# A change to a kernel

A Trainium2 kernel in raw Bass. Each change is traced through the code before it is run; then its result is given, and at the end why.

## The inputs

From the reference program:

~~~python
kernel_name = 'mk_seq_postln_d4_jaxref_r8_5e3ff8'
~~~

The reference program's inputs, by name, type and shape:

~~~text
L0_attn_hidden_states: float32 [1, 1024, 512]
L0_attn_up_w: float32 [128, 512]
L0_attn_gate_w: float32 [128, 512]
L0_attn_local_point: float32 [128]
L0_attn_local_approx_output: float32 [512, 128]
L0_attn_fuse_weight: float32 [512, 128, 6]
L0_attn_discount_factor: float32 [6]
L0_attn_ffn_gate_w: float32 [1248, 512]
L0_attn_ffn_up_w: float32 [1248, 512]
L0_attn_ffn_down_w: float32 [512, 1248]
L0_ffn_W_org: float32 [512, 512]
L0_ffn_lora_down: float32 [8, 512, 64]
L0_ffn_lora_up: float32 [8, 64, 512]
L0_ffn_lora_keys: float32 [8, 128]
L0_ffn_Wq: float32 [128, 512]
L1_attn_weight_qkv: float32 [6144, 512]
L1_attn_weight_proj: float32 [512, 4096]
L1_ffn_gate_w: int32 [512, 1792]
L1_ffn_gate_z: int32 [4, 1792]
L1_ffn_gate_s: float32 [4, 1792]
L1_ffn_up_w: int32 [512, 1792]
L1_ffn_up_z: int32 [4, 1792]
L1_ffn_up_s: float32 [4, 1792]
L1_ffn_down_w: int32 [1792, 512]
L1_ffn_down_z: int32 [14, 512]
L1_ffn_down_s: float32 [14, 512]
L2_attn_Win: float32 [64, 512]
L2_attn_bin: float32 [64]
L2_attn_ln1_w: float32 [4, 64]
L2_attn_ln1_b: float32 [4, 64]
L2_attn_phz_re: float32 [4, 64]
L2_attn_phz_im: float32 [4, 64]
L2_attn_lc_re: float32 [4, 64]
L2_attn_lc_im: float32 [4, 64]
L2_attn_sc_lin: float32 [4, 64]
L2_attn_ln2_w: float32 [4, 64]
L2_attn_ln2_b: float32 [4, 64]
L2_attn_W1: float32 [4, 256, 64]
L2_attn_b1: float32 [4, 256]
L2_attn_W2: float32 [4, 64, 256]
L2_attn_b2: float32 [4, 64]
L2_attn_lnl_w: float32 [64]
L2_attn_lnl_b: float32 [64]
L2_attn_Wout: float32 [512, 64]
L2_attn_bout: float32 [512]
L2_ffn_W_base: float32 [512, 512]
L2_ffn_b_base: float32 [512]
L2_ffn_A: float32 [64, 512]
L2_ffn_B: float32 [512, 64]
L2_ffn_WL: float32 [64, 512]
L2_ffn_WR: float32 [512, 64]
L3_attn_wq_w: float32 [512, 512]
L3_attn_wq_b: float32 [512]
L3_attn_wk_w: float32 [16, 512]
L3_attn_wk_b: float32 [16]
L3_attn_wv_w: float32 [16, 512]
L3_attn_wv_b: float32 [16]
L3_attn_wo_w: float32 [512, 512]
L3_attn_wo_b: float32 [512]
L3_ffn_w_gate: int32 [1376, 512]
L3_ffn_w_up: int32 [1376, 512]
L3_ffn_w_down: int32 [512, 1376]
L3_ffn_scale_gate: float32 []
L3_ffn_scale_up: float32 []
L3_ffn_scale_down: float32 []
~~~

## The kernel

This version passes the check below. Parts that the changes do not touch are left out, as marked.

~~~python
from contextlib import ExitStack
import numpy as np
import concourse.bass as bass
from concourse import mybir
F32 = mybir.dt.float32
F32R = mybir.dt.float32r
BF16 = mybir.dt.bfloat16
I32 = mybir.dt.int32
ALU = mybir.AluOpType
ACT = mybir.ActivationFunctionType
AX = mybir.AxisListType
P = 128
TOK = 1024
DIM = 512
NT = TOK // P
KC = DIM // P
HALF = 512
# ... lines 18 to 20 left out
class Chip:
    def __init__(self, nc, ctx):
        self.nc, self.ctx = nc, ctx
        self.x_tok = self.sb("x_tok", [P, NT, DIM], F32)
        self.x_feat = self.sb("x_feat", [P, KC, TOK], F32)
# ... lines 26 to 30 left out
        self.tail_sems = [self.sem(n) for n in Tail.NAMES]
# ... lines 32 to 34 left out
        self.ffn_base["loaded"] = [0, 0]
        self.tails = self.ln_count = 0
        psum = ctx.enter_context(nc.psum_tensor("psum", [P, 8, 512], F32))
        self.bank = [psum[:, i, :] for i in range(8)]
    def sb(self, name, shape, dt, ctx=None):
        return (ctx or self.ctx).enter_context(self.nc.sbuf_tensor(name, shape, dt))
    def sem(self, name):
        return self.ctx.enter_context(self.nc.semaphore(name))
class Tail:
    NAMES = ("out_ready", "out_taken", "ln_step", "var_ready", "std_ready", "normed", "transposed", "feat_ready")
    def __init__(self, chip, out_bank, tr_bank, last=False):
        self.c, self.out_bank, self.tr_bank, self.last = chip, out_bank, tr_bank, last
        (self.out_ready, self.out_taken, self.ln_step, self.var_ready, self.std_ready, self.normed,
         self.transposed, self.feat_ready) = chip.tail_sems
        self.base = NT * chip.tails
        chip.tails += 1
    def dve(self, dve, t, bias=None):
        c, nc = self.c, self.c.nc
        row = c.x_tok[:, t, :]
        def step(ins):
            c.ln_count += 1
            ins.then_inc(self.ln_step, 1)
            dve.wait_ge(self.ln_step, c.ln_count)
        dve.wait_ge(self.out_ready, self.base + t + 1)
        if bias is None:
            nc.vector.tensor_tensor(row, row, self.out_bank[t % 2][:, :], ALU.add).then_inc(self.out_taken, 1)
            dve.wait_ge(self.out_taken, self.base + t + 1)
        else:
            nc.vector.tensor_tensor(row, row, self.out_bank[t % 2][:, :], ALU.add).then_inc(self.out_taken, 1)
            dve.wait_ge(self.out_taken, self.base + t + 1)
            step(nc.vector.tensor_tensor(row, row, bias[:, :], ALU.add))
        step(nc.vector.bn_stats(c.stats[:, t, :], row))
        nc.vector.bn_aggr(c.mean_var[:, t, :], c.stats[:, t, :]).then_inc(self.var_ready, 1)
        dve.wait_ge(self.std_ready, self.base + t + 1)
        step(nc.vector.reciprocal(c.rstd[:, t:t + 1], c.std[:, t:t + 1]))
        nc.vector.tensor_scalar(row, row, c.mean_var[:, t, 0:1], c.rstd[:, t:t + 1],
                                ALU.subtract, ALU.mult).then_inc(self.normed, 1)
# ... lines 72 to 76 left out
    def act_copy(self, act, t):
# ... lines 78 to 80 left out
        nc.scalar.copy(c.x_feat[:, :, t * P:(t + 1) * P], src).then_inc(self.feat_ready, 1)
    def act(self, act):
        for t in range(NT):
            self.act_std(act, t)
            if t and not self.last:
                self.act_copy(act, t - 1)
        if not self.last:
            self.act_copy(act, NT - 1)
            act.wait_ge(self.feat_ready, self.base + NT)
    def pe(self, pe, t):
        c, nc = self.c, self.c.nc
# ... lines 92 to 98 stand in the diff
                                      c.x_tok[:, t, k * P:(k + 1) * P], c.ident[:, :])
        ins.then_inc(self.transposed, 1)
def each_tile(eng, tiles, body):
    body(0, 0, True)
    body(1, 1, True)
    if tiles >= 4:
        with eng.Fori(1, tiles // 2) as i:
            body(2 * i, 0, False)
# ... lines 107 to 122 stand in the diff
            nc.gpsimd.memset(c.ident[:, :], 0.0).then_inc(zeroed, 1)
            pool.wait_ge(zeroed, 1)
            nc.gpsimd.affine_select(out=c.ident[:, :], in_=c.ident[:, :], compare_op=ALU.not_equal, fill=1.0,
                                    base=0, pattern=[[-1, P]], channel_multiplier=1).then_inc(ready, 1)
# ... lines 127 to 133 stand in the diff
    width = up_width + (DIM if quantised else 0)
    per = -(-tiles // 2)
    groups = (range(0, per), range(per, tiles))
    with ExitStack() as own:
        def sb(n, shape, dt, scope=own):
            return c.sb(f"{name}_{n}", shape, dt, scope)
        def sem(n):
            return c.sem(f"{name}_{n}")
        w_down = sb("w_down", [P, tiles, DIM], F32)
        hidden = sb("hidden", [P, tiles, TOK], F32)
        with ExitStack() as up_stage:
# ... lines 145 to 148 left out
            if zeros is not None:
                z_int = sb("z_int", [P, width], I32, up_stage)
                s_all = sb("s_all", [P, width], F32, up_stage)
            if scale is not None:
                sc = sb("sc", [P, 3], F32, up_stage)
            gate = sb("gate", [P, HALF], F32, up_stage)
        wd = sb("wd", [P, 2, tiles, DIM], F32R)
        part_h = sb("part_h", [P, 2, 2, per, P], F32R)
        g_bank, u_bank = c.bank[0:2], c.bank[2:4]
        tail = Tail(c, c.bank[4:6], c.bank[6:8], last is not None)
        base = c.ffn_base
        (x_hi, x_lo, w_hi, w_lo, gate_done, up_done, gated, product, wd_hi, wd_lo, h_hi, h_lo, h_used,
         dequantised) = c.ffn_sems
        loaded = c.ffn_loaded
        if not quantised:
            down_loaded = sem("down_loaded")
        if zeros is not None:
            zs_loaded, centred = sem("zs_loaded"), sem("centred")
        if scale is not None:
            scale_loaded = sem("scale_loaded")
        if last is not None:
            stored = sem("stored")
        def split_h(engine, t, g, part):
            src = hidden[:, groups[g].start:groups[g].stop, t * P:(t + 1) * P]
            n, u = len(groups[g]), 2 * t + g
            if part == 0:
                if t and g == 0:
                    engine.wait_ge(h_used, base["h_used"] + t)
                elif t:
# ... lines 178 to 187 left out
                else:
                    engine.wait_ge(wd_hi, base["wd_hi"] + f + 1)
                    nc.vector.tensor_tensor(wd[:, 1, f, :], w_down[:, f, :], wd[:, 0, f, :].bitcast(F32),
                                            ALU.subtract).then_inc(wd_lo, 1)
# ... lines 192 to 197 stand in the diff
                def load(f, slot, first):
                    if not first:
                        sp.wait_ge(w_lo, base["w_lo"] + f - 1)
                    sp.dma_start(w_int[:, slot, :], weights[f]).then_inc(loaded[slot], 16)
                    if zeros is not None:
                        if not (first and slot == 0):
                            sp.wait_ge(dequantised, base["dequantised"] + f)
                        sp.dma_start(z_int[:, :], zeros[f].partition_broadcast(P)).then_inc(zs_loaded, 16)
                        sp.dma_start(s_all[:, :], scales[f].partition_broadcast(P)).then_inc(zs_loaded, 16)
                    if first and slot == 1 and extra_loads is not None:
                        extra_loads(sp)
                    if first and slot == 1 and not quantised:
                        sp.dma_start(w_down[:, :, :], down).then_inc(down_loaded, 16)
                each_tile(sp, tiles, load)
                if last is not None:
                    for t in range(NT):
                        sp.wait_ge(tail.normed, tail.base + t + 1)
                        sp.dma_start(last[t], c.x_tok[:, t, :]).then_inc(stored, 16)
                    sp.wait_ge(stored, 16 * NT)
            @block.tensor
            def _(pe):
                if extra_pe is not None:
                    extra_pe[0](pe)
                def gate_and_up(f, slot, first):
                    pe.wait_ge(w_lo, base["w_lo"] + f + 1)
                    for half in range(2):
# ... lines 224 to 227 left out
                        for which, bank, done in ((0, g_bank, gate_done), (1, u_bank, up_done)):
                            for k in range(KC):
                                at = (which * KC + k) * P
                                for n, (w_part, x_part) in enumerate(PASSES):
                                    ins = nc.tensor.matmul(bank[half][:, :], w_up[:, slot, w_part, at:at + P],
                                                           x[:, x_part, k, half * HALF:(half + 1) * HALF],
# ... lines 234 to 236 left out
                for t in range(NT):
                    if t >= 2:
                        pe.wait_ge(tail.out_taken, tail.base + t - 1)
                    if extra_pe is not None:
                        extra_pe[1](pe, t, tail.out_bank[t % 2])
                    for g in range(2):
                        pe.wait_ge(h_lo, base["h_lo"] + 2 * t + g + 1)
                        for f in groups[g]:
                            if t == 0:
                                pe.wait_ge(wd_lo, base["wd_lo"] + f + 1)
                            for n, (h_part, w_part) in enumerate(PASSES):
                                ins = nc.tensor.matmul(tail.out_bank[t % 2][:, :],
                                                       part_h[:, g, h_part, f - groups[g].start, :],
                                                       wd[:, w_part, f, :],
                                                       start=f == 0 and n == 0 and extra_pe is None,
                                                       stop=f == tiles - 1 and n == 2)
                        ins.then_inc(h_used if g == 0 else tail.out_ready, 1)
                        if g == 0 and t:
                            tail.pe(pe, t - 1)
                tail.pe(pe, NT - 1)
            @block.scalar
# ... lines 258 to 263 stand in the diff
                        act.wait_ge(dequantised, base["dequantised"] + f + 1)
                    else:
                        act.wait_ge(loaded[slot], base["loaded"][slot] + 8 * (f - slot) + 16)
                    if not first:
# ... lines 268 to 280 left out
                if extra_act is not None:
                    extra_act(act)
# ... lines 283 to 300 left out
                if not tail.last:
                    tail.act_copy(act, NT - 1)
                    act.wait_ge(tail.feat_ready, tail.base + NT)
            @block.vector
            def _(dve):
                if scale is not None:
                    dve.wait_ge(scale_loaded, 16 * len(scale))
                def split_w_up(f, slot, first):
                    if zeros is not None:
                        dve.wait_ge(loaded[slot], base["loaded"][slot] + 8 * (f - slot) + 16)
# ... lines 311 to 318 left out
                    elif quantised:
                        dve.wait_ge(loaded[slot], base["loaded"][slot] + 8 * (f - slot) + 16)
                        for i in range(2):
                            at = slice(i * KC * P, (i + 1) * KC * P)
# ... lines 323 to 329 left out
                def multiply(f):
                    for half in range(2):
                        dve.wait_ge(gated, base["gated"] + 2 * f + half + 1)
                        dve.wait_ge(up_done, base["up_done"] + 2 * f + half + 1)
                        nc.vector.tensor_tensor(hidden[:, f, half * HALF:(half + 1) * HALF], gate[:, :],
# ... lines 335 to 339 left out
                for half in range(2):
                    dve.wait_ge(x_hi, base["x_hi"] + half + 1)
                    cols = slice(half * HALF, (half + 1) * HALF)
                    nc.vector.tensor_tensor(x[:, 1, :, cols], c.x_feat[:, :, cols], x[:, 0, :, cols].bitcast(F32),
                                            ALU.subtract).then_inc(x_lo, 1)
                split_w_up(1, 1, True)
                if extra_dve is not None:
                    extra_dve(dve)
# ... lines 348 to 365 left out
    for slot in range(2):
        base["loaded"][slot] += 16 * len(range(slot, tiles, 2))
def gradient_ffn(c, a):
    nc = c.nc
    G, GRAD_ORDER_MIN, THD = 6, 4, 2.5
    tiles = a["L0_w"].shape[0]
    with ExitStack() as own:
        def sb(n, shape):
            return c.sb(f"series_{n}", shape, F32, own)
        with ExitStack() as before_terms:
            w_proj = c.sb("series_w_proj", [P, 2, KC, P], F32, before_terms)
        terms = sb("terms", [P, G + 1, TOK])
        w_fuse = sb("w_fuse", [P, G + 1, DIM])
        delta, keep = sb("delta", [P, TOK]), sb("keep", [P, TOK])
        point, disc = sb("point", [P, 1]), sb("disc", [P, G])
        diff, ratio = sb("diff", [P, G]), sb("ratio", [P, G])
# ... lines 382 to 397 stand in the diff
                                               start=k == 0, stop=k == KC - 1)
            ins.then_inc(projected, 1)
        def series(pe, t, bank):
            if t == 0:
                pe.wait_ge(fuse_loaded, 16)
                pe.wait_ge(step, G + 5)
            for m in range(G + 1):
                nc.tensor.matmul(bank[:, :], terms[:, m, t * P:(t + 1) * P], w_fuse[:, m, :],
# ... lines 406 to 409 left out
        def make_terms(dve):
            count = 0
            def then(ins):
                nonlocal count
                count += 1
                ins.then_inc(step, 1)
                dve.wait_ge(step, count)
# ... lines 417 to 420 left out
            for half in range(2):
                cols = slice(half * HALF, (half + 1) * HALF)
                nc.vector.tensor_copy(terms[:, 0, cols], c.bank[4 + half][:, :])
                then(nc.vector.tensor_scalar(delta[:, cols], c.bank[6 + half][:, :], point[:, 0:1], None,
                                             ALU.subtract))
            then(nc.vector.tensor_scalar(keep[:, :], delta[:, :], THD, None, ALU.is_le))
            then(nc.vector.scalar_tensor_tensor(keep[:, :], delta[:, :], -THD, keep[:, :], ALU.is_ge, ALU.mult))
            dve.wait_ge(ratio_ready, 1)
            for m in range(1, G + 1):
                then(nc.vector.scalar_tensor_tensor(terms[:, m, :], terms[:, m - 1, :], ratio[:, m - 1:m],
# ... lines 431 to 450 stand in the diff
        def sem(n):
            return c.sem(f"lora_{n}")
        w_org, w_eff = sb("w_org", [P, KC, DIM]), sb("w_eff", [P, KC, DIM])
        down, up, up_c = sb("down", [P, RC, DIM]), sb("up", [P, RC, DIM]), sb("up_c", [P, RC, DIM])
        wq, keys = sb("wq", [P, KC, K]), sb("keys", [P, E])
        mean, q, q_wide = sb("mean", [P, KC]), sb("q", [P, 1]), sb("q_wide", [P, P])
# ... lines 457 to 463 stand in the diff
        delta_ready, eff_ready, step = sem("delta"), sem("eff"), sem("step")
        with nc.Block() as block:
            @block.sync
            def _(sp):
                sp.dma_start(wq[:, :, :], a["L0_wq"]).then_inc(q_loaded, 16)
                sp.dma_start(keys[:, :], a["L0_keys"]).then_inc(q_loaded, 16)
# ... lines 470 to 478 stand in the diff
                pe.wait_ge(mean_ready, 1)
                for k in range(KC):
                    ins = nc.tensor.matmul(c.bank[0][:, 0:1], wq[:, k, :], mean[:, k:k + 1],
                                           start=k == 0, stop=k == KC - 1)
                ins.then_inc(q_ready, 1)
                pe.wait_ge(wide_ready, 1)
                nc.tensor.matmul(c.bank[1][:, 0:E], q_wide[:, :], keys[:, :], start=True, stop=True)\
                    .then_inc(scores_ready, 1)
                pe.wait_ge(w_loaded, 48)
                pe.wait_ge(coeff_ready, 1)
                for i in range(KC):
                    for r in range(RC):
                        ins = nc.tensor.matmul(c.bank[i][:, :], down[:, r, i * P:(i + 1) * P], up_c[:, r, :],
                                               start=r == 0, stop=r == RC - 1)
                    ins.then_inc(delta_ready, 1)
                pe.wait_ge(eff_ready, KC)
                for t in range(NT):
# ... lines 496 to 508 stand in the diff
                def then(ins):
                    nonlocal count
                    count += 1
                    ins.then_inc(step, 1)
                    dve.wait_ge(step, count)
                then(nc.vector.tensor_reduce(mean[:, :], c.x_feat[:, :, :], AX.X, ALU.add))
                nc.vector.tensor_scalar(mean[:, :], mean[:, :], 1.0 / TOK, None, ALU.mult).then_inc(mean_ready, 1)
                dve.wait_ge(q_ready, 1)
                then(nc.vector.tensor_copy(q[:, :], c.bank[0][:, 0:1]))
# ... lines 518 to 520 left out
                then(nc.vector.tensor_reduce(top[:, :], c.bank[1][:, 0:E], AX.X, ALU.max))
                nc.vector.tensor_scalar(neg[:, :], top[:, :], -(K ** -0.5), None, ALU.mult).then_inc(top_ready, 1)
                dve.wait_ge(e_ready, 1)
                then(nc.vector.tensor_reduce(total[:, :], e[:, :], AX.X, ALU.add))
# ... lines 525 to 527 left out
                for r in range(RC):
                    for h in range(P // R):
                        rows, expert = slice(h * R, (h + 1) * R), r * (P // R) + h
                        ins = nc.vector.tensor_scalar(up_c[rows, r, :], up[rows, r, :],
                                                      coeff[rows, expert:expert + 1], None, ALU.mult)
                ins.then_inc(coeff_ready, 1)
                for i in range(KC):
                    dve.wait_ge(delta_ready, i + 1)
                    nc.vector.tensor_tensor(w_eff[:, i, :], w_org[:, i, :], c.bank[i][:, :], ALU.add)\
# ... lines 537 to 600 stand in the diff
    with ExitStack() as own:
        def sb(n, shape):
            return c.sb(f"two_{n}", shape, F32, own)
        def sem(n):
            return c.sem(f"two_{n}")
        base, w_eff, bias = sb("base", [P, KC, DIM]), sb("w_eff", [P, KC, DIM]), sb("bias", [P, DIM])
        low, high = sb("low", [R, 2, DIM]), sb("high", [R, 2, DIM])
        low_sum, high_sum = sb("low_sum", [R, DIM]), sb("high_sum", [R, DIM])
        tail = Tail(c, c.bank[4:6], c.bank[6:8])
        loaded, summed, delta_ready, eff_ready = sem("loaded"), sem("summed"), sem("delta"), sem("eff")
        base_loaded = sem("base_loaded")
        with nc.Block() as block:
            @block.sync
            def _(sp):
                sp.dma_start(low[:, :, :], a["L2_low"]).then_inc(loaded, 16)
                sp.dma_start(high[:, :, :], a["L2_high"]).then_inc(loaded, 16)
                sp.dma_start(base[:, :, :], a["L2_base"]).then_inc(base_loaded, 16)
                sp.dma_start(bias[:, :], a["L2_bias"].partition_broadcast(P)).then_inc(base_loaded, 16)
            @block.tensor
            def _(pe):
                pe.wait_ge(summed, 2)
                for i in range(KC):
                    nc.tensor.matmul(c.bank[i][:, :], low_sum[:, i * P:(i + 1) * P], high_sum[:, :],
                                     start=True, stop=True).then_inc(delta_ready, 1)
                pe.wait_ge(eff_ready, KC)
                for t in range(NT):
                    product_tiles(c, pe, tail, w_eff, t)
                    if t:
                        tail.pe(pe, t - 1)
                tail.pe(pe, NT - 1)
            @block.scalar
            def _(act):
                tail.act(act)
            @block.vector
            def _(dve):
                dve.wait_ge(loaded, 32)
                for pair, total in ((low, low_sum), (high, high_sum)):
                    nc.vector.tensor_tensor(total[:, :], pair[:, 0, :], pair[:, 1, :], ALU.add).then_inc(summed, 1)
                dve.wait_ge(base_loaded, 32)
                for i in range(KC):
                    dve.wait_ge(delta_ready, i + 1)
                    nc.vector.scalar_tensor_tensor(w_eff[:, i, :], c.bank[i][:, :], SCALING, base[:, i, :],
                                                   ALU.mult, ALU.add).then_inc(eff_ready, 1)
                for t in range(NT):
                    tail.dve(dve, t, bias)
C_DIM, C_DEPTH, C_FF = 64, 4, 256
class Rotation:
    LEVELS = 10
    def __init__(self, c, own):
# ... lines 650 to 654 left out
        self.other = c.sb("rot_other", [P, C_DEPTH, TOK // 2], F32, own)
        self.tmp = c.sb("rot_tmp", [P, C_DEPTH, TOK // 2], F32, own)
        self.par = c.sb("rot_par", [P, 4, C_DEPTH], F32, own)
        self.turn = c.sb("rot_turn", [P, self.LEVELS, 2, C_DEPTH], F32, own)
        self.small = c.sb("rot_small", [P, 8, C_DEPTH], F32, own)
        self.sign = c.sb("rot_sign", [P, 1], F32, own)
        self.loaded, self.step = c.sem("rot_loaded"), c.sem("rot_step")
# ... lines 662 to 664 left out
    def load(self, sp, a):
        sp.dma_start(self.par[:, :, :], a["L2_par"]).then_inc(self.loaded, 16)
    def act(self, act):
        nc, small = self.c.nc, self.small
        act.wait_ge(self.size_ready, 1)
        nc.scalar.activation(small[:, 5, :], small[:, 4, :], ACT.Sqrt).then_inc(self.root_ready, 1)
        act.wait_ge(self.size_ready, 2)
        nc.scalar.activation(self.decay[:, :], small[:, 6, :], ACT.Tanh).then_inc(self.decay_ready, 1)
    def dve(self, dve):
# ... lines 674 to 682 left out
        dve.wait_ge(self.loaded, 16)
# ... lines 684 to 687 left out
        then(tt(length, big, zero, ALU.add))
# ... lines 689 to 694 left out
        tt(size, size, root, ALU.add).then_inc(self.size_ready, 1)
# ... lines 696 to 715 left out
    def pool(self, pool):
        nc, wave, other, tmp = self.c.nc, self.wave, self.other, self.tmp
        count = 0
        def then(ins):
            nonlocal count
            count += 1
            ins.then_inc(self.step, 1)
            pool.wait_ge(self.step, count)
        mul = nc.gpsimd.tensor_tensor
        for half, (re, im, sign) in enumerate(((1.0, 0.0, 1.0), (0.0, 1.0, -1.0))):
# ... lines 726 to 741 left out
        pool.wait_ge(self.loaded, 16)
# ... lines 743 to 747 left out
def conv_stack(c, a):
    nc, rot = c.nc, c.rot
    FT = C_FF // P
    LOW = C_DIM
    with ExitStack() as own:
        def sb(n, shape):
            return c.sb(f"conv_{n}", shape, F32, own)
        def sem(n):
            return c.sem(f"conv_{n}")
# ... lines 757 to 759 left out
        cols, col, last_cols = sb("cols", [P, C_DEPTH, 4 + FT]), sb("col", [P, 4 + FT]), sb("last_cols", [LOW, 2])
# ... lines 761 to 770 left out
        tail = Tail(c, c.bank[4:6], c.bank[6:8])
        tr_bank, half_bank, ff_bank = c.bank[0:2], (c.bank[2], c.bank[7]), c.bank[3:7]
        HT = NT // 2
        loaded, const = sem("loaded"), sem("const")
        step, h_in = sem("step"), sem("h_in")
# ... lines 776 to 781 left out
        with nc.Block() as block:
            @block.sync
            def _(sp):
                for dst, src in ((w_in, "C_in"), (w_out, "C_out"), (w1_all, "C_w1"), (w2, "C_w2"), (cols, "C_cols"),
                                 (last_cols, "C_last")):
                    sp.dma_start(dst[:], a[src]).then_inc(loaded, 16)
                for i, src in enumerate(("C_b2", "C_sc")):
                    part = rows[:, i * C_DEPTH:(i + 1) * C_DEPTH, :]
                    sp.dma_start(part, a[src].partition_broadcast(P)).then_inc(loaded, 16)
                sp.dma_start(rows[:, 2 * C_DEPTH, :], a["C_bin"].partition_broadcast(P)).then_inc(loaded, 16)
                sp.dma_start(out_bias[:, :], a["C_bout"].partition_broadcast(P)).then_inc(loaded, 16)
            @block.gpsimd
            def _(pool):
# ... lines 795 to 803 left out
                pool.wait_ge(loaded, LOADS)
# ... lines 805 to 813 left out
                def prepare(i, first):
# ... lines 815 to 819 left out
                    nc.gpsimd.tensor_copy(col[:, :], cols[:, i, :]).then_inc(col_ready, 1)
# ... lines 821 to 827 left out
            def _(pe):
                pe.wait_ge(loaded, LOADS)
# ... lines 830 to 882 left out
            def _(act):
                act.wait_ge(loaded, LOADS)
# ... lines 885 to 906 left out
            def _(dve):
                state_of = {"count": 0, "base": 0}
                def then(ins):
                    state_of["count"] += 1
                    ins.then_inc(step, 1)
                    dve.wait_ge(step, state_of["base"] + state_of["count"])
# ... lines 913 to 919 left out
                def norm(n, copies):
                    for half in range(2):
# ... lines 922 to 927 left out
                        ts(var[:, at], total[:, at], 1.0 / LOW, EPS, ALU.mult, ALU.add).then_inc(var_ready, 1)
# ... lines 929 to 934 left out
                dve.wait_ge(loaded, LOADS)
                dve.wait_ge(rot.half_ready, 1)
                dve.wait_ge(rot.decay_ready, 1)
# ... lines 938 to 942 left out
                with dve.Fori(0, C_DEPTH) as i:
                    state_of["count"], state_of["base"] = PRE, STEPS * i
                    norm(2 * i, 2)
                    for half in range(2):
# ... lines 947 to 953 left out
                        tt(back[:, part], state[:, part], rot.wave[:, i, part], ALU.mult).then_inc(back_ready, 1)
# ... lines 955 to 973 left out
def attention_plan():
# ... lines 975 to 983 left out
    plan, pending, step, value_lag = [], [], 0, 5
# ... lines 985 to 1036 left out
def causal_attention(c, a):
# ... lines 1038 to 1043 left out
    with ExitStack() as own:
        def sb(n, shape, dt=F32, scope=own):
            return c.sb(f"mqa_{n}", shape, dt, scope)
        def sem(n):
            return c.sem(f"mqa_{n}")
        wq, wo = sb("wq", [P, KC, DIM]), sb("wo", [P, KC, DIM])
# ... lines 1050 to 1065 left out
        w_loaded, wo_loaded, const = sem("w_loaded"), sem("wo_loaded"), sem("const")
# ... lines 1067 to 1070 left out
        max_ready, max_taken, step = sem("max_ready"), sem("max_taken"), sem("step")
# ... lines 1072 to 1078 left out
        def cols(t):
            return slice(t * P, (t + 1) * P)
        with nc.Block() as block:
            @block.sync
            def _(sp):
                for dst, src in ((wq, "A_wq"), (wk, "A_wk"), (bq, "A_bq"), (bk, "A_bk")):
                    sp.dma_start(dst[:], a[src]).then_inc(w_loaded, 16)
                sp.dma_start(wo[:, :, :], a["A_wo"]).then_inc(wo_loaded, 16)
                sp.dma_start(bo[:, :], a["A_bo"].partition_broadcast(P)).then_inc(wo_loaded, 16)
                for m in range(KC):
                    sp.wait_ge(q_split, 2 * m + 2)
                    for j in range(4):
                        src = slice(32 * j, 32 * j + 32)
                        for slot, part in enumerate((q_hi, q_hi, q_lo)):
                            sp.dma_start(stack[32 * slot:32 * slot + 32, 4 * m + j, :].bitcast(F32),
                                         part[src, m % 2, :].bitcast(F32))\
                                .then_inc(stacked[m], 16)
                for event in plan:
                    if event[0] == "shift_rows":
                        i = event[1]
                        sp.wait_ge(turn_taken, turn_use[event] + 1)
                        sp.dma_start(stack[SPLIT:SHIFTED, :, cols(order[i])].bitcast(F32), rows[:, i % 2, :].bitcast(F32))\
                            .then_inc(rows_sent[i % 2], 16)
            @block.gpsimd
            def _(pool):
                nc.gpsimd.memset(ident_b[:, :], 0.0)
                nc.gpsimd.memset(hide_k[:, :], 0.0)
                nc.gpsimd.memset(hide_q[:, :, :], 0.0).then_inc(const, 1)
                pool.wait_ge(const, 1)
                nc.gpsimd.affine_select(out=ident_b[:, :], in_=ident_b[:, :], compare_op=ALU.not_equal, fill=1.0,
                                        base=0, pattern=[[-1, P]], channel_multiplier=1)
                nc.gpsimd.affine_select(out=hide_k[:, :], in_=hide_k[:, :], compare_op=ALU.is_ge, fill=HIDE,
                                        base=0, pattern=[[-1, P]], channel_multiplier=1)
                nc.gpsimd.affine_select(out=hide_q[:, :, :], in_=hide_q[:, :, :], compare_op=ALU.is_ge, fill=HIDE,
                                        base=0, pattern=[[0, 4], [1, P]], channel_multiplier=-1).then_inc(const, 1)
            @block.tensor
            def _(pe):
# ... lines 1116 to 1141 left out
                for event in plan:
# ... lines 1143 to 1202 left out
                    elif kind == "project":
                        if i == 0:
                            pe.wait_ge(wo_loaded, 32)
# ... lines 1206 to 1216 left out
            def _(act):
                act.wait_ge(w_loaded, 64)
                for head in range(2):
                    for half in range(2):
                        part, bank = slice(half * HALF, (half + 1) * HALF), c.bank[4 + 2 * head + half]
# ... lines 1222 to 1234 left out
                for event in plan:
# ... lines 1236 to 1266 left out
                    elif kind == "feat":
                        act.wait_ge(feat_turned, i + 1)
                        nc.scalar.copy(c.x_feat[:, :, cols(qt)], turn_bank.rearrange("p (k n) -> p k n", k=KC))\
                            .then_inc(turn_taken, 1)
            @block.vector
            def _(dve):
                count = 0
                def then(ins):
                    nonlocal count
                    count += 1
                    ins.then_inc(step, 1)
                    dve.wait_ge(step, count)
                tt, ts, stt = nc.vector.tensor_tensor, nc.vector.tensor_scalar, nc.vector.scalar_tensor_tensor
                last = slice(SPLIT, SHIFTED)
# ... lines 1281 to 1284 left out
                mid = slice(32, 64)
                for head in range(2):
                    for half in range(2):
                        part, bank = slice(half * HALF, (half + 1) * HALF), c.bank[4 + 2 * head + half]
                        dve.wait_ge(k_rounded, 2 * head + half + 1)
                        stt(keys[mid, head, part], bank[mid, :], bk[mid, head:head + 1],
                            keys[mid, head, part].bitcast(F32), ALU.add, ALU.subtract).then_inc(k_split, 1)
                for n in range(2 * KC):
                    m, half = divmod(n, 2)
                    part = slice(half * HALF, (half + 1) * HALF)
                    dve.wait_ge(q_rounded, n + 1)
                    stt(q_lo[:, m % 2, part], c.bank[n % 4], bq[:, m:m + 1],
                        q_hi[:, m % 2, part].bitcast(F32), ALU.add, ALU.subtract).then_inc(q_split, 1)
                dve.wait_ge(v_turned, 1)
                nc.vector.tensor_copy(v[:, :, :], c.bank[4][:, 0:NT * 2 * HD].rearrange("p (t d) -> p t d", t=NT))\
# ... lines 1300 to 1302 left out
                for event in plan:
                    kind, i = event[0], event[1]
                    qt = order[i]
                    row = c.x_tok[:, qt, :]
                    segments = -(-(qt + 1) * P // HALF)
                    if kind == "max":
                        _, _, n, heads, lo, width = event
                        dve.wait_ge(max_ready, n + 1)
                        nc.vector.tensor_reduce(top[:, i % 2, lo // HALF, heads[0]:heads[-1] + 1],
# ... lines 1312 to 1314 left out
                    elif kind == "shift":
# ... lines 1316 to 1328 left out
                    elif kind == "heads":
# ... lines 1330 to 1342 left out
                    elif kind == "project":
                        dve.wait_ge(out_ready, i + 1)
                        if i == 0:
                            dve.wait_ge(wo_loaded, 32)
                        tt(row, row, turn_bank, ALU.add).then_inc(turn_taken, 1)
                        dve.wait_ge(turn_taken, turn_use[event] + 1)
                        then(tt(row, row, bo[:, :], ALU.add))
                        then(nc.vector.bn_stats(c.stats[:, qt, :], row))
                        nc.vector.bn_aggr(c.mean_var[:, qt, :], c.stats[:, qt, :]).then_inc(var_ready, 1)
                    elif kind == "norm":
                        dve.wait_ge(std_ready, i + 1)
# ... lines 1354 to 1389 stand in the diff
            conv_stack(c, a)
        if "L2_ffn" in LAYERS:
            two_loras(c, a)
        if "L3_attn" in LAYERS:
            causal_attention(c, a)
        swiglu(c, "L3_ffn", a["L3_w"].shape[0], a["L3_w"],
               scale=[a["L3_scale_gate"], a["L3_scale_up"], a["L3_scale_down"]], last=out_rows)
def up_tiles(w, tiles):
    w = np.asarray(w)
    w = np.pad(w, ((0, 0), (0, tiles * P - w.shape[1])))
    return w.reshape(KC, P, tiles, P).transpose(2, 1, 0, 3).reshape(tiles, P, KC * P)
def down_tiles(w, tiles):
    w = np.asarray(w)
    return np.pad(w, ((0, tiles * P - w.shape[0]), (0, 0))).reshape(tiles, P, w.shape[1])
def chunks(w):
    return w.reshape(-1, P, w.shape[1]).transpose(1, 0, 2)
def layout(v):
    v = {k: np.asarray(x) for k, x in v.items()}
    x = np.asarray(v["L0_attn_hidden_states"])[0]
    a = {"x_tok": x, "x_feat": x.T}
    a["L1_w"] = np.concatenate([up_tiles(v["L1_ffn_gate_w"], 14), up_tiles(v["L1_ffn_up_w"], 14),
                                down_tiles(v["L1_ffn_down_w"], 14)], 2)
    for n, k in (("z", "z"), ("s", "s")):
        g, u, d = (np.asarray(v[f"L1_ffn_{w}_{k}"]) for w in ("gate", "up", "down"))
        cols = lambda m: m.reshape(KC, 14, P).transpose(1, 0, 2).reshape(14, KC * P)
        a["L1_" + n] = np.concatenate([cols(g), cols(u), d], 1)
# ... lines 1416 to 1419 left out
    a["L0_w"] = np.concatenate([up_tiles(v["L0_attn_ffn_gate_w"].T, 10), up_tiles(v["L0_attn_ffn_up_w"].T, 10)], 2)
    a["L0_down"] = down_tiles(v["L0_attn_ffn_down_w"].T, 10).transpose(1, 0, 2)
    a["L0_proj"] = np.stack([chunks(v["L0_attn_up_w"].T), chunks(v["L0_attn_gate_w"].T)], 1)
# ... lines 1423 to 1427 left out
    a["L0_lora_down"] = chunks(v["L0_ffn_lora_down"].transpose(0, 2, 1).reshape(DIM, DIM))
    a["L0_up"] = chunks(v["L0_ffn_lora_up"].reshape(DIM, DIM))
    a["L0_wq"] = chunks(v["L0_ffn_Wq"].T)
    a["L0_keys"] = v["L0_ffn_lora_keys"].T
    qkv = v["L1_attn_weight_qkv"].reshape(8, 6, P, DIM)
    a["L1_wv"] = qkv[:, 5].transpose(1, 0, 2)
    a["L1_wo"] = v["L1_attn_weight_proj"].reshape(DIM, 8, 4, P).transpose(1, 3, 2, 0)
    k_w, k_b = v["L3_attn_wk_w"].T, v["L3_attn_wk_b"]
    wk, bk = np.zeros((DIM, 2, P), k_w.dtype), np.zeros((P, 2), k_b.dtype)
# ... lines 1437 to 1459 left out
def kernel(**inputs):
# ... lines 1461 to 1464 left out
    args = {k[3:]: nc.dram_tensor(k, v.shape, mybir.dt.from_np(v.dtype), kind="ExternalInput").ap()
            for k, v in arrays.items()}
    out = nc.dram_tensor("out_0_dram", (TOK, DIM), F32, kind="ExternalOutput").ap()
    build(nc, args, out)
    r = run_bass_kernel_spmd(nc, [arrays], core_ids=[0])
    return r.results[0]["out_0_dram"].reshape(1, TOK, DIM)
~~~

## The check

Each version is built for the chip and then run in the instruction-level simulator with its race detector on. The run must end, and the outputs must be finite and agree with the reference within bounds. A version can fail by a data race, a semaphore race, a deadlock, NaN or inf, wrong values, a read of memory that it has not written, or a refusal by the build. The simulator fills memory that was never written with NaN and refuses most reads of bytes that still belong to an earlier tile. The race detector takes semaphore waits and drains, with what follows from them, as order. Queue order serves between TensorE's matmuls and transposes, except in the row-tile case below; on another engine it does not order a compute instruction's write after an earlier compute instruction's read, whatever the distance. It also counts as data races, when nothing orders them, two engines on one PSUM bank and 32-partition quadrant, reads included; two matmuls from different row tiles of one tiling mode into one bank and quadrant; and two Pool instructions in which different Q7 cores both read or both write the same 16 partitions, the cores being counted from each operand's start partition. A wait on an engine's compute instruction covers its earlier compute instructions. Most reads of SBUF or PSUM bytes last written under another tensor's name are refused, padding included.

## Change 1, to the kernel above

~~~diff
--- before.py
+++ after.py
@@ -92,7 +92,7 @@
         if self.last:
             return
         pe.wait_ge(self.normed, self.base + t + 1)
-        if t >= 2:
+        if t + self.base >= 2:
             pe.wait_ge(self.feat_ready, self.base + t - 1)
         for k in range(KC):
             ins = nc.tensor.transpose(self.tr_bank[t % 2][:, k * P:(k + 1) * P],
@@ -107,16 +107,11 @@
             body(2 * i + 1, 1, False)
     if tiles % 2:
         body(tiles - 1, 0, False)
-def setup(c, x_tok_dram, x_feat_dram):
+def setup(c):
     nc = c.nc
     c.eps = c.sb("eps", [P, 1], F32)
-    loaded, ready, zeroed = c.sem("x_loaded"), c.sem("const_ready"), c.sem("ident_zeroed")
+    ready, zeroed = c.sem("const_ready"), c.sem("ident_zeroed")
     with nc.Block() as block:
-        @block.sync
-        def _(sp):
-            sp.dma_start(c.x_feat[:, :, :], x_feat_dram.rearrange("(k p) n -> p k n", p=P)).then_inc(loaded, 16)
-            sp.dma_start(c.x_tok[:, :, :], x_tok_dram.rearrange("(t p) n -> p t n", p=P)).then_inc(loaded, 16)
-            sp.wait_ge(loaded, 32)
         @block.gpsimd
         def _(pool):
             nc.gpsimd.memset(c.eps[:, :], EPS)
@@ -127,7 +122,7 @@
             pool.wait_ge(ready, 1)
 PASSES = ((0, 0), (0, 1), (1, 0))
 def swiglu(c, name, tiles, weights, zeros=None, scales=None, scale=None, down=None, last=None,
-           extra_loads=None, extra_dve=None, extra_pe=None, extra_act=None):
+           x_loaded=None, first_loads=None, extra_loads=None, extra_dve=None, extra_pe=None, extra_act=None):
     nc = c.nc
     quantised = down is None
     up_width = 2 * KC * P
@@ -192,6 +187,8 @@
         with nc.Block() as block:
             @block.sync
             def _(sp):
+                if first_loads is not None:
+                    first_loads(sp)
                 if scale is not None:
                     for i, s in enumerate(scale):
                         sp.dma_start(sc[:, i:i + 1], s.partition_broadcast(P)).then_inc(scale_loaded, 16)
@@ -258,6 +255,8 @@
             def _(act):
                 for half in range(2):
                     cols = slice(half * HALF, (half + 1) * HALF)
+                    if x_loaded is not None:
+                        act.wait_ge(x_loaded, 16 * (half + 1))
                     nc.scalar.copy(x[:, 0, :, cols], c.x_feat[:, :, cols]).then_inc(x_hi, 1)
                 def split_w_up(f, slot, first):
                     if quantised:
@@ -382,16 +381,23 @@
         proj_loaded, small_loaded = c.sem("series_proj_loaded"), c.sem("series_small_loaded")
         fuse_loaded, projected = c.sem("series_fuse_loaded"), c.sem("series_projected")
         diff_ready, ratio_ready = c.sem("series_diff_ready"), c.sem("series_ratio_ready")
-        step = c.sem("series_step")
+        step, x_loaded, tok_loaded = c.sem("series_step"), c.sem("x_loaded"), c.sem("x_tok_loaded")
+        def stream(sp):
+            sp.dma_start(w_proj[:, :, :, :], a["L0_proj"]).then_inc(proj_loaded, 16)
+            for half in range(2):
+                cols = slice(half * HALF, (half + 1) * HALF)
+                sp.dma_start(c.x_feat[:, :, cols], a["x_feat"].rearrange("(k p) n -> p k n", p=P)[:, :, cols])\
+                    .then_inc(x_loaded, 16)
         def loads(sp):
-            sp.dma_start(w_proj[:, :, :, :], a["L0_proj"]).then_inc(proj_loaded, 16)
             sp.dma_start(point[:, :], a["L0_point"]).then_inc(small_loaded, 16)
             sp.dma_start(disc[:, :], a["L0_disc"].partition_broadcast(P)).then_inc(small_loaded, 16)
             sp.dma_start(w_fuse[:, :, :], a["L0_fuse"]).then_inc(fuse_loaded, 16)
+            sp.dma_start(c.x_tok[:, :, :], a["x_tok"].rearrange("(t p) n -> p t n", p=P)).then_inc(tok_loaded, 16)
         def project(pe):
             pe.wait_ge(proj_loaded, 16)
-            for which in range(2):
-                for half in range(2):
+            for half in range(2):
+                pe.wait_ge(x_loaded, 16 * (half + 1))
+                for which in range(2):
                     for k in range(KC):
                         ins = nc.tensor.matmul(c.bank[4 + 2 * which + half][:, :], w_proj[:, which, k, :],
                                                c.x_feat[:, k, half * HALF:(half + 1) * HALF],
@@ -431,20 +437,23 @@
                                                     delta[:, :], ALU.mult, ALU.mult))
                 if m == GRAD_ORDER_MIN + 1:
                     then(nc.vector.tensor_tensor(terms[:, m, :], terms[:, m, :], keep[:, :], ALU.mult))
-        swiglu(c, "L0_attn", tiles, a["L0_w"], down=a["L0_down"], extra_loads=loads, extra_dve=make_terms,
+            dve.wait_ge(tok_loaded, 16)
+        swiglu(c, "L0_attn", tiles, a["L0_w"], down=a["L0_down"], x_loaded=x_loaded, first_loads=stream,
+               extra_loads=loads, extra_dve=make_terms,
                extra_pe=(project, series), extra_act=ratios)
 def product_tiles(c, pe, tail, w, t, chunks=KC):
     nc = c.nc
-    if t >= 2:
+    if t + tail.base >= 2:
         pe.wait_ge(tail.out_taken, tail.base + t - 1)
     for k in range(chunks):
         ins = nc.tensor.matmul(tail.out_bank[t % 2][:, :], c.x_feat[:, k, t * P:(t + 1) * P], w[:, k, :],
                                start=k == 0, stop=k == chunks - 1)
     ins.then_inc(tail.out_ready, 1)
-def merged_lora(c, a):
+def lora_then_single_key(c, a):
     nc = c.nc
     E, R, K = 8, 64, P
     RC = E * R // P
+    KV, PER, SLOTS = 8, 4, 4
     with ExitStack() as own:
         def sb(n, shape):
             return c.sb(f"lora_{n}", shape, F32, own)
@@ -457,7 +466,12 @@
         top, neg, e, total, inv, coeff = (sb("top", [P, 1]), sb("neg", [P, 1]), sb("e", [P, E]),
                                           sb("total", [P, 1]), sb("inv", [P, 1]), sb("coeff", [P, E]))
         ones = sb("ones", [P, P])
+        wv, wo = sb("wv", [P, KV, DIM]), sb("wo", [P, SLOTS, PER, DIM])
+        pair, wo_sum, w_values = sb("pair", [P, 2, DIM]), sb("wo_sum", [P, KV, DIM]), sb("w_values", [P, KC, DIM])
         tail = Tail(c, c.bank[4:6], c.bank[6:8])
+        tail_values = Tail(c, c.bank[4:6], c.bank[6:8])
+        wv_loaded, wo_loaded = sem("wv_loaded"), [sem(f"wo_loaded{g}") for g in range(SLOTS)]
+        paired, summed, merged, values_ready = sem("paired"), sem("summed"), sem("merged"), sem("values_ready")
         w_loaded, q_loaded = sem("w_loaded"), sem("q_loaded")
         ones_ready, mean_ready, q_ready, wide_ready = sem("ones"), sem("mean"), sem("q"), sem("wide")
         scores_ready, top_ready, e_ready, coeff_ready = sem("scores"), sem("top"), sem("e"), sem("coeff")
@@ -470,9 +484,16 @@
                 sp.dma_start(up[:, :, :], a["L0_up"]).then_inc(w_loaded, 16)
                 sp.dma_start(down[:, :, :], a["L0_lora_down"]).then_inc(w_loaded, 16)
                 sp.dma_start(w_org[:, :, :], a["L0_org"]).then_inc(w_loaded, 16)
+                c.rot.load(sp, a)
+                sp.dma_start(wv[:, :, :], a["L1_wv"]).then_inc(wv_loaded, 16)
+                for g in range(KV):
+                    if g >= SLOTS:
+                        sp.wait_ge(paired, g - SLOTS + 1)
+                    sp.dma_start(wo[:, g % SLOTS, :, :], a["L1_wo"][g]).then_inc(wo_loaded[g % SLOTS], 16)
             @block.gpsimd
             def _(pool):
                 nc.gpsimd.memset(ones[:, :], 1.0).then_inc(ones_ready, 1)
+                c.rot.pool(pool)
             @block.tensor
             def _(pe):
                 pe.wait_ge(q_loaded, 32)
@@ -496,13 +517,32 @@
                     product_tiles(c, pe, tail, w_eff, t)
                     if t:
                         tail.pe(pe, t - 1)
-                tail.pe(pe, NT - 1)
+                pe.wait_ge(wv_loaded, 16)
+                for g in range(KV):
+                    pe.wait_ge(summed, g + 1)
+                    for i in range(KC):
+                        ins = nc.tensor.matmul(c.bank[i][:, :], wv[:, g, i * P:(i + 1) * P], wo_sum[:, g, :],
+                                               start=g == 0, stop=g == KV - 1)
+                        if g == KV - 1:
+                            ins.then_inc(merged, 1)
+                    if g == 1:
+                        tail.pe(pe, NT - 1)
+                pe.wait_ge(tail.feat_ready, tail.base + NT)
+                for t in range(NT):
+                    if t == 0:
+                        pe.wait_ge(values_ready, KC)
+                    product_tiles(c, pe, tail_values, w_values, t)
+                    if t:
+                        tail_values.pe(pe, t - 1)
+                tail_values.pe(pe, NT - 1)
             @block.scalar
             def _(act):
                 act.wait_ge(top_ready, 1)
                 nc.scalar.activation(e[:, :], c.bank[1][:, 0:E], ACT.Exp, bias=neg[:, 0:1], scale=K ** -0.5)\
                     .then_inc(e_ready, 1)
                 tail.act(act)
+                c.rot.act(act)
+                tail_values.act(act)
             @block.vector
             def _(dve):
                 count = 0
@@ -537,64 +577,20 @@
                         .then_inc(eff_ready, 1)
                 for t in range(NT):
                     tail.dve(dve, t)
-def single_key_attention(c, a):
-    nc = c.nc
-    KV, PER = 8, 4
-    with ExitStack() as own:
-        def sb(n, shape):
-            return c.sb(f"single_{n}", shape, F32, own)
-        def sem(n):
-            return c.sem(f"single_{n}")
-        wv, wo = sb("wv", [P, KV, DIM]), sb("wo", [P, KV, PER, DIM])
-        pair, wo_sum, w_eff = sb("pair", [P, 2, DIM]), sb("wo_sum", [P, KV, DIM]), sb("w_eff", [P, KC, DIM])
-        tail = Tail(c, c.bank[4:6], c.bank[6:8])
-        wv_loaded, wo_loaded = sem("wv_loaded"), [sem(f"wo_loaded{g}") for g in range(KV)]
-        paired, summed, merged, eff_ready = sem("paired"), sem("summed"), sem("merged"), sem("eff_ready")
-        with nc.Block() as block:
-            @block.sync
-            def _(sp):
-                c.rot.load(sp, a)
-                sp.dma_start(wv[:, :, :], a["L1_wv"]).then_inc(wv_loaded, 16)
-                for g in range(KV):
-                    sp.dma_start(wo[:, g, :, :], a["L1_wo"][g]).then_inc(wo_loaded[g], 16)
-            block.gpsimd(c.rot.pool)
-            @block.tensor
-            def _(pe):
-                pe.wait_ge(wv_loaded, 16)
-                for g in range(KV):
-                    pe.wait_ge(summed, g + 1)
-                    for i in range(KC):
-                        ins = nc.tensor.matmul(c.bank[i][:, :], wv[:, g, i * P:(i + 1) * P], wo_sum[:, g, :],
-                                               start=g == 0, stop=g == KV - 1)
-                ins.then_inc(merged, 1)
-                pe.wait_ge(eff_ready, 1)
+                    dve.wait_ge(wo_loaded[t % SLOTS], 16 * (t // SLOTS + 1))
+                    if t:
+                        dve.wait_ge(summed, t)
+                    nc.vector.tensor_tensor(pair[:, :, :], wo[:, t % SLOTS, 0:2, :], wo[:, t % SLOTS, 2:4, :],
+                                            ALU.add).then_inc(paired, 1)
+                    dve.wait_ge(paired, t + 1)
+                    nc.vector.tensor_tensor(wo_sum[:, t, :], pair[:, 0, :], pair[:, 1, :], ALU.add)\
+                        .then_inc(summed, 1)
+                c.rot.dve(dve)
+                for i in range(KC):
+                    dve.wait_ge(merged, i + 1)
+                    nc.vector.tensor_copy(w_values[:, i, :], c.bank[i][:, :]).then_inc(values_ready, 1)
                 for t in range(NT):
-                    product_tiles(c, pe, tail, w_eff, t)
-                    if t:
-                        tail.pe(pe, t - 1)
-                tail.pe(pe, NT - 1)
-            @block.scalar
-            def _(act):
-                c.rot.act(act)
-                tail.act(act)
-            @block.vector
-            def _(dve):
-                c.rot.dve(dve)
-                for g in range(KV):
-                    dve.wait_ge(wo_loaded[g], 16)
-                    if g:
-                        dve.wait_ge(summed, g)
-                    nc.vector.tensor_tensor(pair[:, :, :], wo[:, g, 0:2, :], wo[:, g, 2:4, :], ALU.add)\
-                        .then_inc(paired, 1)
-                    dve.wait_ge(paired, g + 1)
-                    nc.vector.tensor_tensor(wo_sum[:, g, :], pair[:, 0, :], pair[:, 1, :], ALU.add)\
-                        .then_inc(summed, 1)
-                dve.wait_ge(merged, 1)
-                for i in range(KC):
-                    ins = nc.vector.tensor_copy(w_eff[:, i, :], c.bank[i][:, :])
-                ins.then_inc(eff_ready, 1)
-                for t in range(NT):
-                    tail.dve(dve, t)
+                    tail_values.dve(dve, t)
 def two_loras(c, a):
     nc = c.nc
     R, SCALING = 64, 16 / 64
@@ -1354,36 +1350,16 @@
                         then(nc.vector.reciprocal(c.rstd[:, qt:qt + 1], c.std[:, qt:qt + 1]))
                         ts(row, row, c.mean_var[:, qt, 0:1], c.rstd[:, qt:qt + 1], ALU.subtract, ALU.mult)\
                             .then_inc(normed, 1)
-def only_rotation(c, a):
-    with c.nc.Block() as block:
-        @block.sync
-        def _(sp):
-            c.rot.load(sp, a)
-        @block.vector
-        def _(dve):
-            c.rot.dve(dve)
-        @block.scalar
-        def _(act):
-            c.rot.act(act)
-        @block.gpsimd
-        def _(pool):
-            c.rot.pool(pool)
 LAYERS = ["L0_attn", "L0_ffn", "L1_attn", "L1_ffn", "L2_attn", "L2_ffn", "L3_attn", "L3_ffn"]
 def build(nc, a, out):
     with ExitStack() as ctx:
         c = Chip(nc, ctx)
-        setup(c, a["x_tok"], a["x_feat"])
-        if "L0_attn" in LAYERS:
-            gradient_ffn(c, a)
+        setup(c)
+        gradient_ffn(c, a)
         out_rows = out.rearrange("(t p) n -> t p n", p=P)
-        if "L0_ffn" in LAYERS:
-            merged_lora(c, a)
         with ExitStack() as scope:
             c.rot = Rotation(c, scope)
-            if "L1_attn" in LAYERS:
-                single_key_attention(c, a)
-            elif "L2_attn" in LAYERS:
-                only_rotation(c, a)
+            lora_then_single_key(c, a)
         if "L1_ffn" in LAYERS:
             swiglu(c, "L1_ffn", a["L1_w"].shape[0], a["L1_w"], zeros=a["L1_z"], scales=a["L1_s"])
         if "L2_attn" in LAYERS:
~~~

### Trace

1. Hunks in order.
- `Tail.pe`: the tr_bank guard becomes `t + self.base >= 2`; touches banks 6, 7 and `feat_ready`.
- `setup`: loses the `sync` block, both x loads and the `loaded` wait of 32; `x_feat`, `x_tok`.
- `swiglu`: new arguments `x_loaded`, `first_loads`; `first_loads(sp)` runs first on SP; ACT waits `x_loaded` at 16 * (half + 1) before each half of `x`.
- `gradient_ffn`: `stream` loads `w_proj` and two halves of `x_feat`, both halves on `x_loaded`; `loads` adds `x_tok` on `tok_loaded`; `project` swaps its loops and waits on `x_loaded`; `make_terms` ends with a `tok_loaded` wait.
- `product_tiles`: guard `t + tail.base >= 2`, on `out_taken`, banks 4, 5.
- `lora_then_single_key`: merges two blocks. New buffers are `wv`, `wo` with 4 slots, `pair`, `wo_sum`, `w_values`. New semaphores are `wv_loaded`, `wo_loaded[4]`, `paired`, `summed`, `merged`, `values_ready`. It has two tails, and rotation work on SP, Pool, ACT and DVE.
- `build`: drops the layer conditions on `L0_attn`, `L0_ffn` and `L1_attn`, and `only_rotation`; opens `Rotation` before the merged block.

2. Tail guards. The first swiglu tail has base 0, `tail` has base 8 and `tail_values` base 16. In `Tail.pe` with base 16, t = 0 waits `feat_ready` >= 15 and t = 1 waits 16. Bank 6 was last read by the copy of tile 6 of base 8, which is increment 15; bank 7 by tile 7, which is 16. In `product_tiles` at base 16, t = 0 waits `out_taken` >= 15 and t = 1 waits 16, the adds of tiles 6 and 7. With t = 5 the wait is 20, tile 3 of the same tail and the same bank 5. At base 0 the old condition results. These values are exact.

3. Who writes `x_tok` before its first read? DVE reads rows in the tail after `make_terms`, whose last line is `dve.wait_ge(tok_loaded, 16)`. `tok_loaded` has one DMA, so 16 means all landed. PE transposes `x_tok` only after `normed`, which DVE gives later. `loads` is issued in trip `first and slot == 1`, which waits on nothing. This closes.

4. Who writes `x_feat` before its first read? `stream` issues on SP, with no wait between:
`sp.dma_start(c.x_feat[:, :, cols], ...).then_inc(x_loaded, 16)` for half 0, then for half 1.
The readers that wait on `x_loaded` are ACT, with `act.wait_ge(x_loaded, 16 * (half + 1))` before `nc.scalar.copy(x[:, 0, :, cols], c.x_feat[:, :, cols])`, and PE in `project` with the same values.
Half 0 waits for 16 and half 1 for 32. The total possible is 32, so the second wait needs both DMAs whole.
Can the first be met without half 0's DMA having finished? Each DMA has dim 0 of 128 partitions, so it runs on 16 engines, and each posts +1 when its own share lands. "DMA: Bandwidth & Descriptors" in the Trainium skill says completion is not FIFO per issuing engine, and that two DMAs in flight on one semaphore can meet a threshold with a mixture of their increments. For instance, 10 engines of half 0 plus 6 early completions of half 1 give 16. Six engines' partitions of half 0 may then still be missing when ACT copies columns 0:512.
Does something else order them? SP waits nowhere between the two, `proj_loaded` belongs to a third DMA, and both sit on one queue, which that page says does not order them. Nothing closes this. The wait for 16 can be met by different increments, on ACT and again on PE.

5. Do other partial waits of this kind occur in the new code? `wo_loaded[g % SLOTS]` gets load g = 4 after `sp.wait_ge(paired, 1)`. DVE produced paired 1 after `wo_loaded[0]` >= 16, so load 0 was complete. At g = 7 the wait is `paired` >= 4, behind `wo_loaded[3]` >= 16. One DMA is in flight per semaphore, and the wait for 32 is unambiguous. That same wait also frees slot g % 4 for overwrite, since the `paired` add was its reader. `wv_loaded` has one DMA. `w_loaded` 48 and `q_loaded` 32 are the full sums of their printed loads. Only `x_loaded` is waited at a part of what is outstanding.

6. `project` loops. For half 0, which 0 and 1 fill banks 4 and 6; half 1 fills 5 and 7. Each has its own group over k with `start=k == 0`. `projected` is incremented once at the end, on the last matmul, which covers the earlier ones. The bank contents `make_terms` reads are unchanged. `w_proj` shares bytes with later tensors by the `before_terms` scope: its 4096 bytes per partition are the first of `terms`, and its load now comes earlier, still before `terms` is first written. This closes for `terms`.

7. Merged block, PE and DVE. PE waits `eff_ready` 4 before the first product, so DVE has finished reading banks 0 to 3 before the values matmuls write them. DVE trip t = 0 does tail tile 0, waits `wo_loaded[0]` 16, makes `paired` 1 and `summed` 1. At t = 4 it waits `wo_loaded[0]` 32, and SP needs only `paired` 1. At t = 7 it needs `out_ready` 16, given by the eighth product before PE enters the g loop. PE g = 0 waits `summed` 1, g = 7 waits `summed` 8. `tail.pe(pe, 7)` at g = 1 needs `normed` 16, which DVE gives without PE. No cycle. Does the `pair` rewrite follow its reader? `dve.wait_ge(summed, t)` orders it.

8. Merge output. At g = 7 each bank's matmul increments `merged`, values 1 to 4. DVE waits i + 1 and copies bank i while PE writes bank i + 1, so banks differ. PE waits `values_ready` 4 and `feat_ready` 16 before reading `w_values` and `x_feat`. The groups in banks 0 to 3 stay open across `tail.pe`, which writes banks 6 and 7 only.

9. Rotation order. ACT finishes `tail.act`, then `rot.act`, then `tail_values.act`; DVE does tail tiles, `rot.dve`, copies, then tiles. Both take the same sequence, so `size_ready` and `root_ready` meet. `rot.pool` comes behind the `ones` memset; its printed waits are on its own `step` and `loaded`. Some rotation lines are left out, as is the shape of `wave`.

10. Space. The printed new buffers are 16 + 32 + 4 + 16 + 8 = 76 KiB, beside about 42 KiB of lora weights, 32 KiB of x and 16 KiB of `other` and `tmp`. That is near 166 KiB before `wave` and small tensors, against about 208 KiB. The total cannot be completed, but it is not near the limit.

11. Weighing. The merged block, bank guards and slots hold. The `x_loaded` wait of 16 with two DMAs outstanding is reached at the beginning of the first swiglu block, before any other suspect place. The ambiguity exists on every schedule, even where the data arrives in time. The forecast is a semaphore race on `x_loaded`; the accompanying unordered read of `x_feat` half 0 is its consequence. The remaining doubt is whether the detector treats the two queued DMAs as completing in order.

Verdict before the run: it fails with a semaphore race (chance of passing: 14 in 100).

### Result

The version failed with a semaphore race.

~~~text
SemaphoreRace: Activation (I-734) waits for semaphore $133 x_loaded >= 16, which can be met by SP (I-75) (incremented it to 16) and also by SP (I-76) (incremented it to 32): on hardware the wait may pass after either.
~~~

## Trying a fix

Step 4 found this fault. SP I-75 and I-76 are the two half loads of `x_feat`; Activation I-734 is the first wait, for 16. A repair can give each half its own semaphore; PE in `project` needs the same.

~~~diff
--- before.py
+++ after.py
@@ -257,5 +257,5 @@
                     cols = slice(half * HALF, (half + 1) * HALF)
                     if x_loaded is not None:
-                        act.wait_ge(x_loaded, 16 * (half + 1))
+                        act.wait_ge(x_loaded[half], 16)
                     nc.scalar.copy(x[:, 0, :, cols], c.x_feat[:, :, cols]).then_inc(x_hi, 1)
                 def split_w_up(f, slot, first):
@@ -382,5 +382,6 @@
         fuse_loaded, projected = c.sem("series_fuse_loaded"), c.sem("series_projected")
         diff_ready, ratio_ready = c.sem("series_diff_ready"), c.sem("series_ratio_ready")
-        step, x_loaded, tok_loaded = c.sem("series_step"), c.sem("x_loaded"), c.sem("x_tok_loaded")
+        step, tok_loaded = c.sem("series_step"), c.sem("x_tok_loaded")
+        x_loaded = [c.sem(f"x_loaded{half}") for half in range(2)]
         def stream(sp):
             sp.dma_start(w_proj[:, :, :, :], a["L0_proj"]).then_inc(proj_loaded, 16)
@@ -388,5 +389,5 @@
                 cols = slice(half * HALF, (half + 1) * HALF)
                 sp.dma_start(c.x_feat[:, :, cols], a["x_feat"].rearrange("(k p) n -> p k n", p=P)[:, :, cols])\
-                    .then_inc(x_loaded, 16)
+                    .then_inc(x_loaded[half], 16)
         def loads(sp):
             sp.dma_start(point[:, :], a["L0_point"]).then_inc(small_loaded, 16)
@@ -397,5 +398,5 @@
             pe.wait_ge(proj_loaded, 16)
             for half in range(2):
-                pe.wait_ge(x_loaded, 16 * (half + 1))
+                pe.wait_ge(x_loaded[half], 16)
                 for which in range(2):
                     for k in range(KC):
~~~

Each semaphore now receives one DMA of 16, so a wait for 16 means that half has landed whole, on ACT and on PE. DVE reads `x_feat` behind `x_hi`, hence behind the same wait. One semaphore is added, while the merge dropped several. No space or bank changes. The main risk is a fault in the merged block or in left-out rotation lines that the early stop hid; the printed waits there hold. Chance of passing: 85 in 100.

The patched version passed the check.

The pass bears out, under the checker, that 16 on a semaphore with one DMA means a whole half, on ACT and on PE; the patched version was not run on a chip. The patch cures the fault. It gives up no overlap and no part of the change, and costs one semaphore. Both waits were mended together, so no run tested the PE hunk alone. The printed code shows no other place to mend.

## Why change 1 failed

The message says that either load can meet the wait, and the Trainium skill's "DMA: Bandwidth & Descriptors" gives the reason: two DMAs in flight on one semaphore can meet a threshold with mixed increments. Before the change, `sp.wait_ge(loaded, 32)` in `setup` waited for the full sum of both loads. A chip is exposed too: ACT or PE could read stale partitions of half 0, and the same page reports such stale partitions on trn2 in one test program.

The trace in hindsight. Step 4 decided it, and its reading holds. The result settles step 11's doubt: the checker does not take two DMAs queued on SP as completing in order. The recounts also hold: `out_taken` 15 and 16 at base 16, 76 KiB of new buffers, `wo_loaded[0]` 32 after `paired` 1. The pass of the patched version supports steps 2, 5, 7 and 8 under the checker. Step 9 rested partly on left-out rotation lines, step 10 on the unseen size of `wave`, and step 6 on the left-out wait before `terms` is written. The patched run showed no second fault behind the first.

To carry over. When one load is split into several DMAs so that consumers can start early, check every wait whose value is below the count that the semaphore can reach with all the DMAs then outstanding on it. Queue order on SP does not make such a partial count mean that the first DMA has landed.
